# A change to a kernel

A Trainium2 kernel in raw Bass. Each change is traced through the code before it is run; then its result is given, and at the end why.

## The inputs

The reference program's inputs, by name, type and shape:

~~~text
x: float32 [3125, 256]
src: int32 [53125]
dst: int32 [53125]
edge_attr_4: float32 [53125, 4]
edge_attr_8: float32 [53125, 8]
node_vec1: float32 [3125, 1]
L0_gnn_W_sc0: float32 [64, 64]
L0_gnn_W_sc1: float32 [64, 64]
L0_gnn_W_lin1_0: float32 [64, 64]
L0_gnn_W_lin1_1: float32 [64, 64]
L0_gnn_fc_w0: float32 [8, 64]
L0_gnn_fc_w1: float32 [64, 256]
L0_gnn_W_lin2_0: float32 [128, 64]
L0_gnn_W_lin2_1: float32 [128, 64]
L0_ffn_gamma: float32 [256]
L0_ffn_beta: float32 [256]
L0_ffn_Wr: float32 [256, 8]
L0_ffn_br: float32 [8]
L0_ffn_W1: float32 [8, 256, 512]
L0_ffn_b1: float32 [8, 512]
L0_ffn_W2: float32 [8, 512, 256]
L0_ffn_b2: float32 [8, 256]
L1_gnn_W1: float32 [256, 256]
L1_gnn_a_src1: float32 [4, 64]
L1_gnn_a_dst1: float32 [4, 64]
L1_gnn_b1: float32 [256]
L1_gnn_W2: float32 [256, 256]
L1_gnn_a_src2: float32 [4, 64]
L1_gnn_a_dst2: float32 [4, 64]
L1_gnn_b2: float32 [256]
L1_gnn_W3: float32 [256, 256]
L1_gnn_a_src3: float32 [4, 64]
L1_gnn_a_dst3: float32 [4, 64]
L1_gnn_b3: float32 [256]
L1_ffn_W_gat: float32 [256, 16]
L1_ffn_att_src: float32 [4, 4]
L1_ffn_att_dst: float32 [4, 4]
L1_ffn_b_gat: float32 [16]
L1_ffn_ln_gamma: float32 [16]
L1_ffn_ln_beta: float32 [16]
L1_ffn_W1: float32 [4, 256, 512]
L1_ffn_b1: float32 [4, 512]
L1_ffn_W2: float32 [4, 512, 256]
L1_ffn_b2: float32 [4, 256]
L1_ffn_edge_index: int32 [2, 32768]
~~~

## The kernel

This version passes the check below. Parts that the changes do not touch are left out, as marked.

~~~python
import numpy as np
from contextlib import ExitStack
from collections import namedtuple
import concourse.bass as bass
from concourse import mybir
F32 = mybir.dt.float32
BF16 = mybir.dt.bfloat16
I32 = mybir.dt.int32
ALU = mybir.AluOpType
ACT = mybir.ActivationFunctionType
AX = mybir.AxisListType
ds = bass.ds
P = 128
N = 3125
D = 256
NB = -(-N // P)
NPAD = NB * P
SORT_G = 3
G = 4
LAG = 2
RING = 4
# ... lines 22 to 25 left out
def edge_plan(edges, width):
    step = 2 * SORT_G
    tiles = -(-(-(-edges // P)) // step) * step
# ... lines 29 to 32 left out
def serial(eng, sem, base=0):
    n = [0]
    def step(ins):
        ins.then_inc(sem, 1)
        n[0] += 1
        eng.wait_ge(sem, base + n[0])
    return step
def load_blocks(eng, regs, ap):
    eng.load(regs, ap)
    return [eng.snap(r, min_val=0, max_val=NB - 1) for r in regs]
class Scope:
# ... lines 44 to 53 left out
    def sb(self, name, shape, dt=F32):
        return self.ctx.enter_context(self.nc.sbuf_tensor(f"{self.name}_{name}", shape, dt))
    def ps(self, name, shape, dt=F32):
        return self.ctx.enter_context(self.nc.psum_tensor(f"{self.name}_{name}", shape, dt))
    def sem(self, name):
        self.used.append(self.nc.alloc_semaphore(f"{self.name}_{name}"))
        return self.used[-1]
    def sems(self, name, n):
        return [self.sem(f"{name}{i}") for i in range(n)]
def make_constants(nc, S):
    c = Constants(
        ident=S.sb("ident", [P, P]), ident_b=S.sb("ident_b", [P, P], BF16),
# ... lines 66 to 68 left out
    with Scope(nc, "const") as L:
        ramp_i = L.sb("ramp_i", [P, P], I32)
        part_i = L.sb("part_i", [P, 1], I32)
        made = L.sem("made")
# ... lines 73 to 91 left out
def sort_edges(nc, C, plan, tag, src, dst, attr, sorted_dram, block_of):
    T, KT, W, g = plan.tiles, plan.out, plan.width, SORT_G
    H = NB + 1
    with Scope(nc, f"sort{tag}") as L:
# ... lines 96 to 103 left out
        low = L.sb("low", [P, T], BF16)
        rec = L.sb("rec", [P, T * W])
        rec3 = rec[:, :].rearrange("p (t w) -> p t w", w=W)
# ... lines 107 to 177 left out
        with Scope(nc, f"base{tag}") as B:
# ... lines 179 to 189 left out
            bchain, tiles_made, roomy, excl, cmp, summed = (
# ... lines 191 to 233 left out
        oh2, blkT_made, blkT_copied, rows_made, snapped, counted, looked, added, placed, rec_ready, gate = (
# ... lines 235 to 237 left out
        n_it = T // (2 * g)
        with nc.Block() as block:
            @block.vector
            def _(dve):
                dve.sem_inc(placed, 1)
                with dve.Fori(0, n_it) as i:
                    for s in range(2):
# ... lines 245 to 255 left out
                        for q in range(g):
                            dve.wait_ge(looked, u * g + 2 * g)
                            last = nc.vector.scalar_tensor_tensor(
# ... lines 259 to 267 left out
            def _(act):
                with act.Fori(0, n_it) as i:
                    for s in range(2):
# ... lines 271 to 273 left out
                        nc.scalar.activation(rec_out[s][:, :], rec[:, ds(t * W, g * W)], ACT.Copy).then_inc(rec_ready, 1)
                        act.wait_ge(blkT_made, u + 1)
                        act.wait_ge(looked, u * g)
                        nc.scalar.activation(blkT[s][0:H, :], blkT_ps[s][0:H, 0:g * P], ACT.Copy).then_inc(blkT_copied, 1)
                        for q in range(g):
                            act.wait_ge(counted, u * g + q + g)
                            nc.scalar.activation(snap[s][0:H, q * P:(q + 1) * P], hist_ps[0:H, 0:P],
                                                 ACT.Copy).then_inc(snapped, 1)
            @block.tensor
            def _(pe):
                nc.tensor.matmul(hist_ps[0:H, 0:P], C.ident[0:H, 0:H], first[0:H, :],
                                 start=True, stop=False, skip_group_check=True).then_inc(counted, g)
                pe.sem_inc(looked, g)
# ... lines 287 to 315 left out
            def _(pool):
                with pool.Fori(0, n_it) as i:
                    for s in range(2):
                        u = i * 2 + s
                        pool.wait_ge(placed, u + 2)
                        nc.gpsimd.sem_inc(gate, 1)
                        pool.wait_ge(rec_ready, u + 1)
                        nc.gpsimd.sem_inc(gate, 1)
# ... lines 324 to 327 left out
                for s in range(2):
                    pool.wait_ge(sent[s], n_it * 16 * g)
def loads(eng, sem, pairs):
    for dst, src in pairs:
        eng.dma_start(dst, src).then_inc(sem, 16)
    return 16 * len(pairs)
class Edges:
    def __init__(self, S, tag, plan):
        KT, R = plan.out, plan.rows
        self.plan = plan
        self.src = S.sb(f"{tag}src", [P, KT], I32)
        self.low = S.sb(f"{tag}low", [P, KT])
# ... lines 340 to 349 left out
        self.rec3 = None
def prepare_edges(nc, C, E, tag, rec_dram, rec):
    KT, W, R = E.plan.out, E.plan.width, E.plan.rows
    E.rec3 = rec[:, :].rearrange("p (k w) -> p k w", w=W)
    with Scope(nc, f"prep{tag}") as L:
# ... lines 355 to 362 left out
        got, chain, turned, copied, ended = (L.sem(n) for n in ("got", "chain", "turned", "copied", "ended"))
        with nc.Block() as block:
            @block.sync
            def _(sp):
                by_tile = rec_dram.rearrange("(k r) w -> r k w", r=P)
                for k in range(0, KT, 8 * G):
                    n = min(8 * G, KT - k)
                    sp.dma_start(E.rec3[:, k:k + n, :], by_tile[:, k:k + n, :]).then_inc(got, 16)
            @block.tensor
            def _(pe):
                pe.wait_ge(got, 16 * -(-KT // (8 * G)))
                for q in range(G):
                    mm = nc.tensor.transpose(dst_ps[0:R, q * P:(q + 1) * P], E.rec3[:, q::G, 1], C.ident[:, :])
                mm.then_inc(turned, 1)
                pe.wait_ge(copied, 1)
                nc.tensor.transpose(ends_ps[0:4, 0:R], dst_s[0:R, 0:1].to_broadcast([R, 4]), C.ident[0:R, 0:R])
                nc.tensor.transpose(ends_ps[0:4, R:2 * R], dst_s[0:R, 511:512].to_broadcast([R, 4]),
                                    C.ident[0:R, 0:R]).then_inc(ended, 1)
            @block.vector
            def _(dve):
                link = serial(dve, chain)
                dve.wait_ge(got, 16 * -(-KT // (8 * G)))
# ... lines 385 to 392 left out
                link(nc.vector.tensor_copy(E.low[:, :], b_i[:, :]))
                link(nc.vector.tensor_scalar(b_f[:, :], E.rec3[:, :, 1], 0.0, 1024.0, ALU.min, ALU.mult))
                link(nc.vector.tensor_tensor(E.low[:, :], E.low[:, :], b_f[:, :], ALU.add))
                link(nc.vector.tensor_copy(E.low_b[:, :], E.low[:, :]))
                dve.wait_ge(turned, 1)
# ... lines 398 to 421 left out
def layer_norm(nc, tag, src, dst, width=D, eps=1e-5, scale=None, shift=None):
    with Scope(nc, f"ln{tag}") as L:
# ... lines 424 to 427 left out
        counted, var_ready, root, chain, normed = (
            L.sem(n) for n in ("counted", "var_ready", "root", "chain", "normed"))
        s6 = stats[:, :].rearrange("p (b t) -> p b t", t=6)
        with nc.Block() as block:
            @block.vector
            def _(dve):
                link = serial(dve, chain)
                with dve.Fori(0, NB) as b:
                    nc.vector.bn_stats(stats[:, ds(b * 6, 6)], src[:, ds(b * width, width)]).then_inc(counted, 1)
# ... lines 437 to 447 left out
                with dve.Fori(0, NB) as b:
                    nc.vector.tensor_scalar(dst[:, ds(b * width, width)], src[:, ds(b * width, width)],
                                            mean[:, ds(b, 1)], dev[:, ds(b, 1)],
                                            ALU.subtract, ALU.mult).then_inc(normed, 1)
                if scale is not None:
                    dve.wait_ge(normed, NB)
                    d3 = dst[:, :].rearrange("p (b d) -> p b d", d=width)
                    link(nc.vector.tensor_tensor(d3, d3, scale.unsqueeze(1).to_broadcast([P, NB, width]), ALU.mult))
                    link(nc.vector.tensor_tensor(d3, d3, shift.unsqueeze(1).to_broadcast([P, NB, width]), ALU.add))
            @block.scalar
            def _(act):
                act.wait_ge(var_ready, 1)
                nc.scalar.activation(dev[:, :], dev[:, :], ACT.Sqrt).then_inc(root, 1)
MUL = 64
def equivariant_layer(nc, C, S, a, E, block_of, x, table):
    KT = E.plan.out
# ... lines 464 to 470 stand in the diff
            w = M.sb("w", [MUL, 4 * MUL])
            xs = M.sb("xs", [P, D])
            xT = M.sb("xT", [MUL, 4 * P])
            row = [M.sb(f"row{s}", [P, D]) for s in range(2)]
            xT_ps = M.ps("xT_ps", [P, 512])
            o_ps = M.ps("o_ps", [P, 512])
            gate, ld, zed, split, turned, copied, made, owned, rowed, chain = (
                M.sem(n) for n in ("gate", "ld", "zed", "split", "turned", "copied", "made", "owned", "rowed", "chain"))
            stored = M.sems("stored", 2)
            with nc.Block() as block:
                @block.sync
                def _(sp):
                    loads(sp, ld, [(w[:, 0:64], a["L0_gnn_W_sc0"]), (w[:, 64:128], a["L0_gnn_W_lin1_0"]),
                                   (w[:, 128:192], a["L0_gnn_W_sc1"]), (w[:, 192:256], a["L0_gnn_W_lin1_1"]),
                                   (z[:, :], a["node_vec1"])])
                @block.vector
                def _(dve):
                    link = serial(dve, chain)
                    dve.wait_ge(ld, 80)
                    w3 = w[:, :].rearrange("p (g k v) -> p g k v", g=2, k=2)
                    link(nc.vector.tensor_scalar(w3[:, :, 0, :], w3[:, :, 0, :], float(np.float32(np.sin(np.pi / 8))),
                                                 None, ALU.mult))
                    nc.vector.tensor_scalar(z8[:, :], z[:, :], MUL ** -0.5, None, ALU.mult).then_inc(zed, 1)
                    dve.wait_ge(zed, 1)
# ... lines 495 to 502 stand in the diff
                    with dve.Fori(0, NB // 2) as i:
                        node(i * 2, 0, i * 2, i * 16)
                        node(i * 2 + 1, 1, i * 2 + 1, i * 16)
                    node(NB - 1, 0, NB - 1, 16 * (NB // 2))
                @block.scalar
                def _(act):
                    with act.Fori(0, NB) as b:
                        act.wait_ge(turned, b)
                        xb = xn[:, ds(b * D, D)]
                        nc.scalar.activation(xs[:, 0:MUL], xb[:, 0:MUL], ACT.Copy)
                        nc.scalar.activation(xs[:, MUL:D].rearrange("p (c u) -> p u c", c=3),
                                             xb[:, MUL:D].rearrange("p (u c) -> p u c", c=3), ACT.Copy).then_inc(split, 1)
                        act.wait_ge(turned, b + 1)
                        act.wait_ge(made, b)
                        nc.scalar.activation(xT[:, :], xT_ps[0:MUL, :], ACT.Copy).then_inc(copied, 1)
                @block.tensor
                def _(pe):
                    pe.wait_ge(ld, 80)
                    pe.wait_ge(zed, 1)
                    with pe.Fori(0, NB) as b:
                        pe.wait_ge(split, b + 1)
                        pe.wait_ge(copied, b)
                        pe.sem_inc(gate, 1)
                        for j in range(4):
                            mm = nc.tensor.transpose(xT_ps[0:MUL, j * P:(j + 1) * P], xs[:, j * MUL:(j + 1) * MUL],
                                                     C.ident[:, :])
                        mm.then_inc(turned, 1)
                        pe.wait_ge(copied, b + 1)
                        pe.wait_ge(rowed, b)
                        for j in range(4):
                            k = 0 if j == 0 else 2 * MUL
                            mm = nc.tensor.matmul(o_ps[:, j * P:(j + 1) * P], xT[:, j * P:(j + 1) * P],
                                                  w[:, k:k + 2 * MUL], start=True, stop=True)
                        mm.then_inc(made, 1)
                @block.gpsimd
                def _(pool):
                    def store(b, s, n):
                        pool.wait_ge(rowed, n + 1)
                        nc.gpsimd.dma_start(table[ds(b * P, P), 0:D], row[s][:, :]).then_inc(stored[s], 16)
                    with pool.Fori(0, NB // 2) as i:
                        store(i * 2, 0, i * 2)
                        store(i * 2 + 1, 1, i * 2 + 1)
                    store(NB - 1, 0, NB - 1)
                    pool.wait_ge(stored[0], 16 * (NB // 2 + 1))
                    pool.wait_ge(stored[1], 16 * (NB // 2))
# ... lines 548 to 560 stand in the diff
            hid_ps = M.ps("hid_ps", [P, 512])
            w_ps = [M.ps(f"w_ps{s}", [P, 1024]) for s in range(2)]
            sum_ps = [M.ps(f"sum_ps{s}", [P, 512]) for s in range(2)]
            ld, ready, chain, idxed, attred, turned, copied, hidden, silued, weighted = (
                M.sem(n) for n in ("ld", "ready", "chain", "idxed", "attred", "turned", "copied", "hidden", "silued",
# ... lines 566 to 588 stand in the diff
                                    got[s][:, t * D:(t + 1) * D], None, table[:, 0:D],
# ... lines 590 to 688 stand in the diff
                                    nc.tensor.matmul(o[:, (5 + c) * MUL:(6 + c) * MUL], lhs[1 + c], m[:, 4 * MUL:5 * MUL],
                                                     start=False, stop=False)
# ... lines 691 to 705 stand in the diff
                    w0, w1 = a["L0_gnn_W_lin2_0"], a["L0_gnn_W_lin2_1"]
                    loads(sp, ld, [(w2[0:64, 0:64], w0[64:128, :]), (w2[64:128, 0:64], w0[0:64, :]),
                                   (w2[0:64, 64:128], w1[64:128, :]), (w2[64:128, 64:128], w1[0:64, :])])
                @block.vector
                def _(dve):
                    dve.wait_ge(ld, 64)
                    k = float(np.float32(np.cos(np.pi / 8))) / np.sqrt(16.0) / np.sqrt(2.0 * MUL)
# ... lines 713 to 727 stand in the diff
                        act.wait_ge(turned, b)
                        sums = acc[:, ds(b * 512, 512)]
                        nc.scalar.activation(y[:, 0:2 * MUL], sums[:, 0:2 * MUL], ACT.Copy)
                        for g in range(2):
                            last = nc.scalar.activation(
                                y[:, 2 * MUL:].rearrange("p (c g u) -> p c g u", g=2, c=3)[:, :, g, :],
                                sums[:, (2 + 3 * g) * MUL:(5 + 3 * g) * MUL].rearrange("p (c u) -> p c u", c=3), ACT.Copy)
                        last.then_inc(taken, 1)
                        act.wait_ge(turned, b + 1)
                        act.wait_ge(made, b)
                        nc.scalar.activation(yT[:, :], yT_ps[:, :], ACT.Copy).then_inc(copied, 1)
                @block.tensor
                def _(pe):
                    pe.wait_ge(ready, 1)
                    pe.wait_ge(ld, 64)
                    with pe.Fori(0, NB) as b:
                        pe.wait_ge(taken, b + 1)
                        pe.wait_ge(copied, b)
                        for j in range(4):
                            mm = nc.tensor.transpose(yT_ps[:, j * P:(j + 1) * P], y[:, j * P:(j + 1) * P], C.ident[:, :])
                        mm.then_inc(turned, 1)
                        pe.wait_ge(copied, b + 1)
                        pe.wait_ge(mixed_s, b)
                        for j in range(4):
                            mm = nc.tensor.matmul(o_ps[:, j * MUL:(j + 1) * MUL], yT[:, j * P:(j + 1) * P],
                                                  w2[:, 0:MUL] if j == 0 else w2[:, MUL:], start=True, stop=True)
                        mm.then_inc(made, 1)
def broadcast_rows(ap):
    return ap.partition_broadcast(P)
def gating(nc, tag, logits, gates, n):
    with Scope(nc, f"gate{tag}") as L:
# ... lines 759 to 764 left out
        chain, expd, ready, ramped = L.sem("chain"), L.sem("expd"), L.sem("ready"), L.sem("ramped")
# ... lines 766 to 768 left out
        with nc.Block() as block:
# ... lines 770 to 774 left out
            def _(dve):
# ... lines 776 to 778 left out
                link(nc.vector.tensor_tensor(e3, ramp[:, :].unsqueeze(1).to_broadcast([P, n, n]),
                                             ramp[:, :].unsqueeze(2).to_broadcast([P, n, n]), ALU.is_lt))
                link(nc.vector.tensor_reduce(top[:, :], l3, AX.X, ALU.max))
                nc.vector.tensor_tensor(g3, l3, top[:, :].unsqueeze(2).to_broadcast([P, NB, n]),
                                        ALU.subtract).then_inc(ready, 1)
                for e in range(n):
                    for out, op in ((above, ALU.is_gt), (ties, ALU.is_equal)):
                        last = nc.vector.tensor_tensor(
                            out[:, :].rearrange("p (b e f) -> p b e f", e=n, f=n)[:, :, e, :], l3,
                            l3[:, :, e:e + 1].to_broadcast([P, NB, n]), op)
                link(last)
                t3 = ties[:, :].rearrange("p (b k) -> p b k", b=NB)
                link(nc.vector.tensor_tensor(t3, t3, early[:, :].unsqueeze(1).to_broadcast([P, NB, n * n]), ALU.mult))
# ... lines 792 to 799 left out
            def _(act):
                act.wait_ge(ready, 1)
                nc.scalar.activation(gates[:, :], gates[:, :], ACT.Exp).then_inc(expd, 1)
HID = 512
def experts(nc, C, tag, xn, x, n, a, w1, b1, w2, b2, wr=None, br=None, gates=None):
    KD, KH = D // P, HID // P
    with Scope(nc, f"moe{tag}") as L:
# ... lines 807 to 811 left out
        with Scope(nc, f"moet{tag}") as M:
            block_in = M.sb("block_in", [P, D])
            turned = M.sb("turned", [P, D])
# ... lines 815 to 818 left out
            ld, taken, flipped, copied, kept, routed, logged = (
                M.sem(s) for s in ("ld", "taken", "flipped", "copied", "kept", "routed", "logged"))
            with nc.Block() as block:
# ... lines 822 to 827 left out
                def _(act):
                    with act.Fori(0, NB) as b:
                        act.wait_ge(flipped, b)
                        nc.scalar.activation(block_in[:, :], xn[:, ds(b * D, D)], ACT.Copy).then_inc(taken, 1)
# ... lines 832 to 834 left out
                        nc.scalar.activation(turned[:, :], t_ps[:, 0:D], ACT.Copy).then_inc(copied, 1)
                @block.vector
                def _(dve):
                    with dve.Fori(0, NB) as b:
                        dve.wait_ge(copied, b + 1)
                        nc.vector.tensor_copy(xnT3[:, :, ds(b * P, P)],
                                              turned[:, :].rearrange("p (k n) -> p k n", k=KD)).then_inc(kept, 1)
# ... lines 842 to 846 left out
                def _(pe):
                    if wr is not None:
                        pe.wait_ge(ld, 16 * (KD + 1))
                    with pe.Fori(0, NB) as b:
                        pe.wait_ge(taken, b + 1)
# ... lines 852 to 862 left out
                        else:
                            pe.sem_inc(routed, 1)
        if wr is not None:
            gating(nc, tag, logits, gates, n)
        with Scope(nc, f"moeb{tag}") as M:
# ... lines 868 to 871 left out
            o_ps = M.ps("o_ps", [P, 512])
            ld, gate, taken, flipped, copied, made, added = (
                M.sem(s) for s in ("ld", "gate", "taken", "flipped", "copied", "made", "added"))
            with nc.Block() as block:
# ... lines 876 to 879 left out
                def _(act):
                    with act.Fori(0, NB) as b:
                        act.wait_ge(flipped, b)
                        nc.scalar.activation(g_in[:, :], gates[:, ds(b * n, n)], ACT.Copy).then_inc(taken, 1)
                        act.wait_ge(flipped, b + 1)
                        act.wait_ge(made, b)
                        nc.scalar.activation(gT[:, :], t_ps[0:n, 0:P], ACT.Copy).then_inc(copied, 1)
                @block.vector
                def _(dve):
                    with dve.Fori(0, NB) as b:
                        dve.wait_ge(made, b + 1)
                        xb = x[:, ds(b * D, D)]
                        nc.vector.tensor_tensor(xb, xb, o_ps[:, 0:D], ALU.add).then_inc(added, 1)
                @block.tensor
                def _(pe):
                    pe.wait_ge(ld, 16)
                    with pe.Fori(0, NB) as b:
                        pe.wait_ge(taken, b + 1)
                        pe.wait_ge(copied, b)
                        pe.sem_inc(gate, 1)
                        nc.tensor.transpose(t_ps[0:n, 0:P], g_in[:, :], C.ident[:, :]).then_inc(flipped, 1)
                        pe.wait_ge(copied, b + 1)
                        pe.wait_ge(added, b)
                        pe.sem_inc(gate, 1)
                        nc.tensor.matmul(o_ps[:, 0:D], gT[:, :], b2_s[:, :], start=True, stop=True).then_inc(made, 1)
        BG = 5
        NG = BG * P
        groups = NB // BG
        half = NG // 2
        with Scope(nc, f"moee{tag}") as M:
# ... lines 910 to 915 left out
            gelued, up, down, added, done = (
                M.sem(s) for s in ("gelued", "up", "down", "added", "done"))
            ld = M.sems("ld", 2)
            per = groups * KH * 2
            with nc.Block() as block:
# ... lines 921 to 988 left out
                def _(dve):
                    dve.sem_inc(added, 1)
                    with dve.Fori(0, n // 2) as i:
                        for s in range(2):
                            for b in range(NB):
# ... lines 994 to 997 left out
                                xb = x[:, b * D:(b + 1) * D]
# ... lines 999 to 1001 left out
def turned_one_hots(nc, C, tag, E, columns, out_dram):
    KT = E.plan.out
    with Scope(nc, f"oht{tag}") as L:
# ... lines 1005 to 1008 left out
        n_it = KT // (2 * G)
# ... lines 1010 to 1045 left out
def segment_softmax(nc, C, tag, E, scores):
    KT, R = E.plan.out, E.plan.rows
    with Scope(nc, f"seg{tag}") as L:
# ... lines 1049 to 1055 left out
        runs = L.sb("runs", [4, 2 * P])
        carry = L.sb("carry", [P, 8])
        with Scope(nc, f"sega{tag}") as M:
            e_ps = M.ps("e_ps", [P, 2048])
            small = M.ps("small", [P, 512])
            with nc.Block() as block:
                @block.vector
                def _(dve):
# ... lines 1064 to 1083 left out
                    for k, out in ((0, E.out_first), (4, E.out_last)):
                        for h in range(4):
                            part = peak[0:R, h * 512:(h + 1) * 512]
                            last = nc.vector.scalar_tensor_tensor(part, out[0:R, :], carry[0:R, k + h:k + h + 1], part,
# ... lines 1088 to 1122 left out
def gat_layer(nc, C, S, a, n, E, block_of, h_in, acc, table, oht_src, oht_dst):
    KT, DW = E.plan.out, D + 4
    with Scope(nc, f"gat{n}") as L:
# ... lines 1126 to 1128 left out
        with Scope(nc, f"gatn{n}") as M:
# ... lines 1130 to 1138 left out
            o_ps = M.ps("o_ps", [P, 512])
            ld, chain, ready, taken, flipped, copied, made, rowed = (
                M.sem(s) for s in ("ld", "chain", "ready", "taken", "flipped", "copied", "made", "rowed"))
            stored = M.sems("stored", 2)
            with nc.Block() as block:
# ... lines 1144 to 1158 left out
                def _(dve):
# ... lines 1160 to 1162 left out
                    for k in range(2):
                        last = nc.vector.tensor_tensor(p4[:, k, :, :], w3[:, k, 0:D].unsqueeze(1).to_broadcast([P, 2, D]),
                                                       att[:, :].rearrange("p (g f) -> p g f", g=2), ALU.mult)
                    link(last)
                    for k in range(2):
                        last = nc.vector.tensor_reduce(
# ... lines 1169 to 1210 left out
        with Scope(nc, f"gats{n}") as M:
# ... lines 1212 to 1218 left out
            looked, chosen, multed, reduced, summed = (
                M.sem(s) for s in ("looked", "chosen", "multed", "reduced", "summed"))
            came = M.sems("came", 2)
            n_it = KT // (2 * G)
# ... lines 1223 to 1276 left out
        with Scope(nc, f"gata{n}") as M:
            idx = [M.sb(f"idx{s}", [P, G], I32) for s in range(RING)]
            got = [M.sb(f"got{s}", [P, G * D]) for s in range(RING)]
            msg = [M.sb(f"msg{s}", [P, G * DW]) for s in range(RING)]
            pick = [M.sb(f"pick{s}", [P, G * P]) for s in range(RING)]
            sum_ps = [M.ps(f"sum_ps{s}", [P, 512]) for s in range(LAG * G)]
            idxed, gate, weighed, copied, summed, added, cleared = (
                M.sem(s) for s in ("idxed", "gate", "weighed", "copied", "summed", "added", "cleared"))
            arrived = M.sems("arrived", RING)
            n_it = KT // (RING * G)
            with nc.Block() as block:
# ... lines 1288 to 1310 left out
                def _(dve):
                    blk_regs = [dve.alloc_register(f"gata{n}_blk{t}") for t in range(G)]
# ... lines 1313 to 1327 left out
                    def step(u, s, arrivals, more=True):
                        blks = load_blocks(dve, blk_regs, block_of[0:1, ds(u * G, G)])
                        f = (s + LAG) % RING
                        if more:
                            choose(u + LAG, f)
                            dve.wait_ge(arrived[f], arrivals)
                        for t in range(G):
                            if more:
                                last = weigh(u + LAG, f, t)
                            if t == 0:
                                dve.wait_ge(summed, u + RING + 1)
                            take(u, s, t, blks[t])
                        if more:
                            last.then_inc(weighed, 1)
# ... lines 1342 to 1345 left out
                    for u in range(LAG):
                        choose(u, u)
                        dve.wait_ge(arrived[u], 16 * G)
                        for t in range(G):
                            last = weigh(u, u, t)
# ... lines 1351 to 1369 left out
def gat_output(nc, a, n, acc, h, x):
    DW = D + 4
    with Scope(nc, f"gato{n}") as L:
# ... lines 1373 to 1375 left out
        ld, chain, squares, root = L.sem("ld"), L.sem("chain"), L.sem("squares"), L.sem("root")
# ... lines 1377 to 1379 left out
        with nc.Block() as block:
# ... lines 1381 to 1384 left out
            def _(dve):
# ... lines 1386 to 1388 left out
                for hd in range(4):
                    c = slice(hd * 64, (hd + 1) * 64)
                    last = nc.vector.tensor_tensor(h3[:, :, c], a3[:, :, c], i3[:, :, hd:hd + 1].to_broadcast([P, NB, 64]),
# ... lines 1392 to 1412 left out
def router(nc, C, S, a, E, block_of, xn, table, oht_dst, gates):
    KT, F = E.plan.out, 20
# ... lines 1415 to 1425 left out
            o_ps = M.ps("o_ps", [P, 512])
            ld, chain, taken, flipped, copied, made, kept, ready, stored = (
                M.sem(s) for s in ("ld", "chain", "taken", "flipped", "copied", "made", "kept", "ready", "stored"))
# ... lines 1429 to 1478 left out
        msg = L.sb("msg", [P, KT * F])
# ... lines 1480 to 1485 left out
            idxed, gate, looked, taken = (M.sem(s) for s in ("idxed", "gate", "looked", "taken"))
            arrived, came = M.sems("arrived", 2), M.sems("came", 2)
# ... lines 1488 to 1594 left out
            ld, chain = M.sem("ld"), M.sem("chain")
# ... lines 1596 to 1629 left out
        zeroed, got = L.sem("zeroed"), L.sem("got")
# ... lines 1631 to 1652 left out
GNN = edge_plan(53125 + 625, 16)
# ... lines 1654 to 1656 left out
        C = make_constants(nc, S)
# ... lines 1658 to 1665 left out
        block_of = S.sb("block_of", [1, GNN.out], I32)
# ... lines 1667 to 1709 left out
        ld = L.sem("ld")
# ... lines 1711 to 1722 left out
    src, dst = a.pop("src"), a.pop("dst")
# ... lines 1724 to 1727 left out
    attr = np.zeros((GNN.tiles * P, GNN.width), np.float32)
# ... lines 1729 to 1748 left out
~~~

## The check

Each version is built for the chip and then run in the instruction-level simulator with its race detector on. The run must end, and the outputs must be finite and agree with the reference within bounds. A version can fail by a data race, a semaphore race, a deadlock, NaN or inf, wrong values, a read of memory that it has not written, or a refusal by the build. The simulator fills memory that was never written with NaN and refuses most reads of bytes that still belong to an earlier tile.

## Change 1, to the kernel above

~~~diff
--- before.py
+++ after.py
@@ -464,7 +464,6 @@
     with Scope(nc, "eq") as L:
         z = L.sb("z", [P, NB])
         z8 = L.sb("z8", [P, NB])
-        own = L.sb("own", [P, NB * D])
         with Scope(nc, "eqn") as M:
             xn = M.sb("xn", [P, NB * D])
             layer_norm(nc, "eq", x, xn)
@@ -495,8 +494,12 @@
                     def node(b, s, n, before):
                         dve.wait_ge(made, n + 1)
                         o3 = o_ps[:, :].rearrange("p (j k v) -> p j k v", j=4, k=2)
-                        nc.vector.tensor_scalar(own[:, ds(b * D, D)].rearrange("p (j v) -> p j v", j=4),
-                                                o3[:, :, 0, :], z8[:, ds(b, 1)], None, ALU.mult).then_inc(owned, 1)
+                        xb = x[:, ds(b * D, D)]
+                        nc.vector.scalar_tensor_tensor(xb[:, 0:MUL], o3[:, 0, 0, :], z8[:, ds(b, 1)], xb[:, 0:MUL],
+                                                       ALU.mult, ALU.add)
+                        x3 = xb[:, MUL:].rearrange("p (u c) -> p c u", c=3)
+                        nc.vector.scalar_tensor_tensor(x3, o3[:, 1:4, 0, :], z8[:, ds(b, 1)], x3, ALU.mult,
+                                                       ALU.add).then_inc(owned, 1)
                         dve.wait_ge(stored[s], before)
                         nc.vector.tensor_scalar(row[s][:, :].rearrange("p (j v) -> p j v", j=4),
                                                 o3[:, :, 1, :], z8[:, ds(b, 1)], None, ALU.mult).then_inc(rowed, 1)
@@ -548,13 +551,13 @@
         acc = L.sb("acc", [P, NB * 512])
         with Scope(nc, "eqe") as M:
             fc0 = M.sb("fc0", [G * 8, G * MUL])
-            fc1 = M.sb("fc1", [MUL, 4 * MUL])
-            idx = [M.sb(f"idx{s}", [P, G], I32) for s in range(2)]
-            got = [M.sb(f"got{s}", [P, G * D]) for s in range(2)]
+            fc1 = M.sb("fc1", [2 * MUL, 4 * MUL])
+            idx = [M.sb(f"idx{s}", [P, G], I32) for s in range(RING)]
+            got = [M.sb(f"got{s}", [P, G * D]) for s in range(RING)]
             attr = [M.sb(f"attr{s}", [P, G * 8]) for s in range(2)]
             attrT = M.sb("attrT", [G * 8, P])
-            hid = M.sb("hid", [MUL, G * P])
-            pick = M.sb("pick", [P, G * P])
+            hid = [M.sb(f"hid{s}", [2 * MUL, G * MUL]) for s in range(2)]
+            pick = [M.sb(f"pick{s}", [P, G * P]) for s in range(2)]
             picks = [M.sb(f"picks{s}", [P, G * 4 * P]) for s in range(2)]
             msg = [M.sb(f"msg{s}", [P, G * 512]) for s in range(2)]
             small_ps = M.ps("small_ps", [P, 512])
@@ -566,23 +569,35 @@
                                    "weighted"))
             picked, scaled, messaged, summed, added, gate, cleared = (
                 M.sem(n) for n in ("picked", "scaled", "messaged", "summed", "added", "gate", "cleared"))
-            arrived = M.sems("arrived", 2)
-            n_it = KT // (2 * G)
+            arrived = M.sems("arrived", RING)
+            V = KT // G
+            n_it = V // RING
+            AHEAD = 4
+            def steps(eng, step):
+                for u in range(-AHEAD, 0):
+                    step(u, u % RING, u // RING)
+                with eng.Fori(0, n_it - 1) as i:
+                    for s in range(RING):
+                        step(i * RING + s, s, i)
+                for s in range(RING):
+                    step(V - RING + s, s, n_it - 1)
+            def there(v):
+                return not isinstance(v, int) or 0 <= v < V
+            def after(eng, sem, count):
+                if not isinstance(count, int) or count > 0:
+                    eng.wait_ge(sem, count)
             with nc.Block() as block:
                 @block.sync
                 def _(sp):
                     sp.wait_ge(cleared, 2)
                     loads(sp, ld, [(fc0[8 * t:8 * t + 8, MUL * t:MUL * t + MUL], a["L0_gnn_fc_w0"]) for t in range(G)]
-                          + [(fc1[:, :], a["L0_gnn_fc_w1"])])
+                          + [(fc1[k * MUL:(k + 1) * MUL, :], a["L0_gnn_fc_w1"]) for k in range(2)])
                 @block.gpsimd
                 def _(pool):
                     nc.gpsimd.memset(fc0[:, :], 0.0).then_inc(cleared, 1)
                     with pool.Fori(0, n_it) as i:
-                        for s in range(2):
-                            u = i * 2 + s
-                            pool.wait_ge(messaged, u * G)
-                            nc.gpsimd.tensor_copy(idx[s][:, :], E.src[:, ds(u * G, G)]).then_inc(idxed, 1)
-                            pool.wait_ge(idxed, u + 1)
+                        for s in range(RING):
+                            pool.wait_ge(idxed, i * RING + s + 1)
                             nc.gpsimd.sem_inc(gate, 1)
                             for t in range(G):
                                 nc.gpsimd.indirect_dma_start(
@@ -590,99 +605,96 @@
                                     bass.IndirectOffsetOnAxis(ap=idx[s][:, t:t + 1], axis=0)).then_inc(arrived[s], 16)
                 @block.vector
                 def _(dve):
+                    blk_regs = [dve.alloc_register(f"eqe_blk{t}") for t in range(G)]
                     link = serial(dve, chain)
                     nc.vector.memset(acc[:, :], 0.0).then_inc(cleared, 1)
-                    dve.sem_inc(messaged, G)
                     dve.wait_ge(cleared, 2)
-                    dve.wait_ge(ld, 16 * (G + 1))
+                    dve.wait_ge(ld, 16 * (G + 2))
                     link(nc.vector.tensor_scalar(fc1[:, :], fc1[:, :], MUL ** -0.5, None, ALU.mult))
                     nc.vector.tensor_scalar(fc1[:, 3 * MUL:], fc1[:, 3 * MUL:], 3 ** -0.5, None,
                                             ALU.mult).then_inc(ready, 1)
                     dve.wait_ge(ready, 1)
-                    with dve.Fori(0, n_it) as i:
-                        for s in range(2):
-                            u = i * 2 + s
-                            blks = [dve.value_load(block_of[0:1, ds(u * G + t, 1)], min_val=0, max_val=NB - 1)
-                                    for t in range(G)]
-                            dve.wait_ge(scaled, u)
+                    def message(v, s, t):
+                        src = got[s][:, t * D:(t + 1) * D]
+                        w = w_ps[s % 2][:, t * D:(t + 1) * D]
+                        out = msg[s % 2][:, t * 512:(t + 1) * 512].rearrange("p (g f) -> p g f", g=2)
+                        nc.vector.tensor_tensor(out[:, :, 0:MUL], w[:, 0:2 * MUL].rearrange("p (g u) -> p g u", g=2),
+                                                src[:, 0:MUL].unsqueeze(1).to_broadcast([P, 2, MUL]), ALU.mult)
+                        nc.vector.tensor_tensor(
+                            out[:, :, MUL:].rearrange("p g (c u) -> p g c u", c=3),
+                            w[:, 2 * MUL:].rearrange("p (g u) -> p g u", g=2).unsqueeze(2).to_broadcast([P, 2, 3, MUL]),
+                            src[:, MUL:].rearrange("p (c u) -> p c u", c=3).unsqueeze(1).to_broadcast([P, 2, 3, MUL]),
+                            ALU.mult).then_inc(messaged, 1)
+                    def step(u, s, i):
+                        if there(u):
+                            blks = load_blocks(dve, blk_regs, block_of[0:1, ds(u * G, G)])
+                        if there(u + 2):
+                            after(dve, scaled, u + 1)
                             nc.vector.tensor_tensor(
-                                pick[:, :].rearrange("p (t d) -> p t d", t=G),
+                                pick[s % 2][:, :].rearrange("p (t d) -> p t d", t=G),
                                 C.ramp[:, :].unsqueeze(1).to_broadcast([P, G, P]),
-                                E.low[:, ds(u * G, G)].unsqueeze(2).to_broadcast([P, G, P]),
+                                E.low[:, ds((u + 2) * G, G)].unsqueeze(2).to_broadcast([P, G, P]),
                                 ALU.is_equal).then_inc(picked, 1)
-                            dve.wait_ge(arrived[s], (i + 1) * (16 * G))
-                            dve.wait_ge(weighted, u + 1)
-                            for t in range(G):
-                                src = got[s][:, t * D:(t + 1) * D]
-                                w = w_ps[s][:, t * D:(t + 1) * D]
-                                out = msg[s][:, t * 512:(t + 1) * 512].rearrange("p (g f) -> p g f", g=2)
-                                dve.wait_ge(summed, u * G)
-                                nc.vector.tensor_tensor(out[:, :, 0:MUL], w[:, 0:2 * MUL].rearrange("p (g u) -> p g u", g=2),
-                                                        src[:, 0:MUL].unsqueeze(1).to_broadcast([P, 2, MUL]), ALU.mult)
-                                nc.vector.tensor_tensor(
-                                    out[:, :, MUL:].rearrange("p g (c u) -> p g c u", c=3),
-                                    w[:, 2 * MUL:].rearrange("p (g u) -> p g u", g=2).unsqueeze(2).to_broadcast([P, 2, 3, MUL]),
-                                    src[:, MUL:].rearrange("p (c u) -> p c u", c=3).unsqueeze(1).to_broadcast([P, 2, 3, MUL]),
-                                    ALU.mult).then_inc(messaged, 1)
-                            for t in range(G):
-                                dve.wait_ge(summed, u * G + t + 1 + G)
-                                dve.wait_ge(added, u * G + t)
+                        if there(u + 1):
+                            s1 = (s + 1) % RING
+                            dve.wait_ge(arrived[s1], (i + (1 + (s + 1) // RING)) * (16 * G))
+                            dve.wait_ge(weighted, u + 2)
+                            after(dve, summed, (u + 1) * G)
+                        for t in range(G):
+                            if there(u + 1):
+                                message(u + 1, s1, t)
+                            if there(u):
+                                dve.wait_ge(summed, u * G + (t + 1 + G))
+                                dve.wait_ge(added, u * G + (t + 2))
                                 dst = acc[:, ds(blks[t] * 512, 512)]
                                 nc.vector.tensor_tensor(dst, dst, sum_ps[t % 2][:, :], ALU.add).then_inc(added, 1)
+                    dve.sem_inc(added, 2)
+                    steps(dve, step)
                 @block.scalar
                 def _(act):
-                    with act.Fori(0, n_it) as i:
-                        for s in range(2):
-                            u = i * 2 + s
-                            act.wait_ge(turned, u)
-                            nc.scalar.activation(attr[s][:, :].rearrange("p (t f) -> p t f", t=G),
-                                                 E.rec3[:, ds(u * G, G), 6:14], ACT.Copy).then_inc(attred, 1)
-                            act.wait_ge(turned, u + 1)
-                            act.wait_ge(hidden, u)
+                    def step(u, s, i):
+                        if there(u + 2):
+                            act.wait_ge(hidden, u + 3)
+                            after(act, weighted, u + 1)
+                            nc.scalar.activation(hid[s % 2][:, :], hid_ps[:, 0:G * MUL], ACT.Silu,
+                                                 scale=8 ** -0.5).then_inc(silued, 1)
+                        if there(u + 3):
+                            act.wait_ge(turned, u + 4)
+                            after(act, hidden, u + 3)
                             nc.scalar.activation(attrT[:, :], small_ps[0:G * 8, 0:P], ACT.Copy).then_inc(copied, 1)
-                            act.wait_ge(hidden, u + 1)
-                            act.wait_ge(weighted, u)
-                            nc.scalar.activation(hid[:, :], hid_ps[0:MUL, :], ACT.Silu, scale=8 ** -0.5).then_inc(silued, 1)
-                            act.wait_ge(picked, u + 1)
-                            act.wait_ge(summed, u * G)
+                        if there(u + 1):
+                            act.wait_ge(picked, u + 2)
+                            after(act, summed, (u + 1) * G)
                             for t in range(G):
                                 for c in range(4):
                                     k = (t * 4 + c) * P
-                                    last = nc.scalar.activation(picks[s][:, k:k + P], pick[:, t * P:(t + 1) * P], ACT.Copy,
-                                                                scale=E.rec3[:, ds(u * G + t, 1), 2 + c])
+                                    last = nc.scalar.activation(
+                                        picks[(s + 1) % 2][:, k:k + P], pick[(s + 1) % 2][:, t * P:(t + 1) * P], ACT.Copy,
+                                        scale=E.rec3[:, ds((u + 1) * G + t, 1), 2 + c])
                             last.then_inc(scaled, 1)
+                        if there(u + 4):
+                            after(act, turned, u + 3)
+                            nc.scalar.activation(attr[s % 2][:, :].rearrange("p (t f) -> p t f", t=G),
+                                                 E.rec3[:, ds((u + 4) * G, G), 6:14], ACT.Copy).then_inc(attred, 1)
+                            after(act, messaged, (u + 1) * G)
+                            nc.scalar.activation(idx[s][:, :], E.src[:, ds((u + 4) * G, G)], ACT.Copy).then_inc(idxed, 1)
+                    steps(act, step)
                 @block.tensor
                 def _(pe):
-                    pe.sem_inc(summed, G)
-                    pe.wait_ge(ready, 1)
-                    pe.wait_ge(ld, 16 * (G + 1))
-                    with pe.Fori(0, n_it) as i:
-                        for s in range(2):
-                            u = i * 2 + s
-                            pe.wait_ge(attred, u + 1)
-                            pe.wait_ge(copied, u)
-                            nc.tensor.transpose(small_ps[0:G * 8, 0:P], attr[s][:, :], C.ident[:, :]).then_inc(turned, 1)
-                            pe.wait_ge(copied, u + 1)
-                            pe.wait_ge(silued, u)
-                            for t in range(G):
-                                mm = nc.tensor.matmul(hid_ps[0:MUL, t * P:(t + 1) * P], fc0[:, t * MUL:(t + 1) * MUL],
-                                                      attrT[:, :], start=True, stop=True)
-                            mm.then_inc(hidden, 1)
-                            pe.wait_ge(silued, u + 1)
-                            pe.wait_ge(messaged, u * G)
-                            for t in range(G):
-                                mm = nc.tensor.matmul(w_ps[s][:, t * D:(t + 1) * D], hid[:, t * P:(t + 1) * P], fc1[:, :],
-                                                      start=True, stop=True)
-                            mm.then_inc(weighted, 1)
+                    def step(u, s, i):
+                        if there(u + 3):
+                            pe.wait_ge(attred, u + 4)
+                            after(pe, copied, u + 3)
+                            nc.tensor.transpose(small_ps[0:G * 8, 0:P], attr[(s + 3) % 2][:, :],
+                                                C.ident[:, :]).then_inc(turned, 1)
+                        if there(u):
                             pe.wait_ge(scaled, u + 1)
-                            for t in range(G):
-                                pe.wait_ge(messaged, u * G + t + 1 + G)
-                                if s == 0 and t < 2:
-                                    pe.wait_ge(added, i * (2 * G) + max(t - 1, 0))
-                                else:
-                                    pe.wait_ge(added, u * G + t - 1)
-                                lhs = [picks[s][:, (t * 4 + c) * P:(t * 4 + c + 1) * P] for c in range(4)]
-                                m = msg[s][:, t * 512:(t + 1) * 512]
+                        for t in range(G):
+                            if there(u):
+                                pe.wait_ge(messaged, u * G + (t + 1))
+                                pe.wait_ge(added, u * G + (t + 1))
+                                lhs = [picks[s % 2][:, (t * 4 + c) * P:(t * 4 + c + 1) * P] for c in range(4)]
+                                m = msg[s % 2][:, t * 512:(t + 1) * 512]
                                 o = sum_ps[t % 2]
                                 nc.tensor.matmul(o[:, MUL:5 * MUL], lhs[0], m[:, 0:4 * MUL], start=True, stop=False)
                                 for c in range(3):
@@ -691,15 +703,36 @@
                                     mm = nc.tensor.matmul(o[:, 0:MUL], lhs[1 + c], m[:, (5 + c) * MUL:(6 + c) * MUL],
                                                           start=False, stop=c == 2)
                                 mm.then_inc(summed, 1)
+                            if there(u + 2):
+                                if t == 0:
+                                    pe.wait_ge(silued, u + 3)
+                                if t % 2 == 0:
+                                    after(pe, messaged, u * G + (t + 2))
+                                half = slice(t % 2 * MUL, (t % 2 + 1) * MUL)
+                                mm = nc.tensor.matmul(w_ps[s % 2][:, t * D:(t + 1) * D],
+                                                      hid[s % 2][half, t // 2 * P:(t // 2 + 1) * P], fc1[half, :],
+                                                      start=True, stop=True)
+                        if there(u + 2):
+                            mm.then_inc(weighted, 1)
+                        if there(u + 3):
+                            pe.wait_ge(copied, u + 4)
+                            after(pe, silued, u + 3)
+                            for k in range(2):
+                                mm = nc.tensor.matmul(hid_ps[:, k * P:(k + 1) * P], fc0[:, k * P:(k + 1) * P],
+                                                      attrT[:, :], start=True, stop=True)
+                            mm.then_inc(hidden, 1)
+                    pe.sem_inc(summed, G)
+                    pe.wait_ge(ready, 1)
+                    pe.wait_ge(ld, 16 * (G + 2))
+                    steps(pe, step)
         with Scope(nc, "eqo") as M:
             w2 = M.sb("w2", [P, 2 * MUL])
             y = M.sb("y", [P, 512])
             yT = M.sb("yT", [P, 512])
-            mixed = M.sb("mixed", [P, D])
             yT_ps = M.ps("yT_ps", [P, 512])
             o_ps = M.ps("o_ps", [P, 512])
-            ld, ready, taken, turned, copied, made, mixed_s, outed = (
-                M.sem(n) for n in ("ld", "ready", "taken", "turned", "copied", "made", "mixed_s", "outed"))
+            ld, ready, taken, turned, copied, made, mixed_s = (
+                M.sem(n) for n in ("ld", "ready", "taken", "turned", "copied", "made", "mixed_s"))
             with nc.Block() as block:
                 @block.sync
                 def _(sp):
@@ -713,15 +746,12 @@
                     nc.vector.tensor_scalar(w2[:, :], w2[:, :], float(k), None, ALU.mult).then_inc(ready, 1)
                     with dve.Fori(0, NB) as b:
                         dve.wait_ge(made, b + 1)
-                        nc.vector.scalar_tensor_tensor(mixed[:, :], o_ps[:, 0:D], z[:, ds(b, 1)], own[:, ds(b * D, D)],
-                                                       ALU.mult, ALU.add).then_inc(mixed_s, 1)
-                        dve.wait_ge(mixed_s, b + 1)
                         xb = x[:, ds(b * D, D)]
-                        nc.vector.tensor_tensor(xb[:, 0:MUL], xb[:, 0:MUL], mixed[:, 0:MUL], ALU.add)
-                        x3 = xb[:, MUL:].rearrange("p (u c) -> p u c", c=3)
-                        nc.vector.tensor_tensor(x3, x3, mixed[:, MUL:].rearrange("p (c u) -> p u c", c=3),
-                                                ALU.add).then_inc(outed, 1)
-                        dve.wait_ge(outed, b + 1)
+                        nc.vector.scalar_tensor_tensor(xb[:, 0:MUL], o_ps[:, 0:MUL], z[:, ds(b, 1)], xb[:, 0:MUL],
+                                                       ALU.mult, ALU.add)
+                        x3 = xb[:, MUL:].rearrange("p (u c) -> p c u", c=3)
+                        nc.vector.scalar_tensor_tensor(x3, o_ps[:, MUL:D].rearrange("p (c u) -> p c u", c=3),
+                                                       z[:, ds(b, 1)], x3, ALU.mult, ALU.add).then_inc(mixed_s, 1)
                 @block.scalar
                 def _(act):
                     with act.Fori(0, NB) as b:
~~~

### Trace

1. Hunks in order.
 - `own` (SBUF) goes.
 - `node` adds `o*z8` into `x` through two `scalar_tensor_tensor` instructions; semaphores `owned`, `rowed`.
 - Buffers: `fc1` becomes 128 rows; `idx` and `got` get four slots; `hid` and `pick` get two.
 - `steps`, `there` and `after` are new, with u from -4.
 - Sync loads `fc1` twice. Pool gathers, on `idxed`, `arrived[4]`.
 - Vector: `pick` for u+2, messages for u+1, adds for u.
 - Scalar: silu for u+2, `attrT` for u+3, `picks` for u+1, `attr` and `idx` for u+4.
 - Tensor: transpose u+3, sums u, `w_ps` u+2, `hid_ps` u+3.
 - `eqo`: `mixed` and `outed` go, and `x` is updated from `o_ps` directly.

2. `node`. Is each operand shape right? `o3[:, 1:4, 0, :]` is [P,3,64]. `x3` as `p c u` is [P,3,64] over the same 192 columns. The first instruction covers columns 0:64, so the two are disjoint. Each has one PSUM tensor input (`o3`), an SBUF second input and an SBUF scalar `z8`, which is legal for VectorE. `z8` is guarded by `dve.wait_ge(zed, 1)`. `layer_norm` has already read `x` in an earlier block. Tensor rewrites `o_ps` after `rowed >= b`, raised by the third reader; the Trainium skill's PSUM page calls the VectorE queue strict FIFO. The sum x + own + o*z is the old one, regrouped.

3. Space. `own` frees 25600 bytes per partition. `got` adds 8192, `pick` 2048, `idx` 32; `hid` stays 2048 in total and `fc1` keeps its row length. The net use falls. PSUM is 1+1+4+2 = 8 banks.

4. Loads. The list is four `fc0` pieces plus two `fc1` halves: 6*16 = 96 = `16 * (G + 2)`, waited for by vector and tensor. The `fc0` memset precedes the loads through `cleared >= 2`, one increment from pool and one from vector. Both `fc1` halves are written before scaling, and tensor waits for `ready`.

5. Hidden layout. Does `hid` hold what the weight matmul expects? `fc0[:, k*P:(k+1)*P]` has the columns of tiles 2k and 2k+1, so the output is 64 rows for each and 128 edge columns at `k*P`. The reader takes half `t % 2` and block `t // 2`. For t=3 that is rows 64:128, columns 128:256, which is tile 3. `fc1[half, :]` starts at the same partition and holds the same weights.

6. Prologue.
 - u=-4: scalar fills `attr[0]`, `idx[0]`; `idxed`=1.
 - u=-3: tensor needs `attred` 1, transposes, needs `copied` 1. Scalar needs `turned` 1 and copies. Tensor writes `hid_ps`, `hidden`=1. Scalar then fills `attr[1]`, `idx[1]`.
 - u=-2: scalar needs `hidden` 1 and silus into `hid[0]`. Tensor needs `attred` 2 and `copied` 1, then `silued` 1, and writes `w_ps[0]`, `weighted`=1. Vector picks group 0 into `pick[0]`.
 - u=-1: s=3, i=-1, s1=0. The arrival wait is (-1+2)*64 = 64, and `weighted` >= 1; messages of group 0 run. Scalar makes `picks[0]` on `picked` >= 1.
 - u=0: tensor needs `scaled` 1, `messaged` 1, `added` 1 (preset 2), and sums.
 Every wait is fed by an earlier stage.

7. A middle trip, u=5: s=1, i=1. Vector needs `scaled` 6 before overwriting `pick[1]`, so group 5 has been consumed. s1=2 waits `arrived[2]` >= 128, the second round. `weighted` >= 7 means group 6. `summed` >= 24 is preset 4 plus groups 0 to 4, so `msg[0]` is free of group 4. Adds wait `summed` 20+t+5 and `added` 20+t+2, so the previous add into `acc` has completed. Tensor's sum at index n=20+t needs `added` >= n+1, which is adds through n-2, the last user of `sum_ps[t % 2]`.

8. Is there a cycle between vector and tensor? Vector step u needs `weighted` u+2, from tensor step u-1. That step needs messages u-1, adds no later than its own group's, and `silued` u+2 from scalar step u-1. Scalar step u-1 needs `hidden` u+2 (tensor step u-2), `turned` u+3 (start of tensor step u-1), `picked` u+1 and `messaged` u*G (vector step u-2). All point backwards, except those within one step: silu before the weight matmuls, sums and adds in turn, and the handshake transpose, copy, hidden matmul, which runs in that order on both sides. No deadlock.

9. PSUM reuse. Is `w_ps[s % 2]` overwritten for u+2 while vector still reads group u? Slices 0 and 1 share a bank, and t=0 waits `messaged` >= u*G+2; t=2 waits u*G+4. Whole banks are therefore released before the write. `hid_ps` is rewritten after `silued` u+3, `small_ps` after `copied` u+3.

10. SBUF reuse. `hid[s % 2]` for u+2 waits `weighted` >= u+1, group u read. `attrT` for u+3 waits `hidden` >= u+3. `attr[s % 2]` for u+4 waits `turned` >= u+3. `picks` for u+1 waits `summed` >= (u+1)*G. `idx[s]` for u+4 waits `messaged` >= (u+1)*G, and those messages themselves waited for the gathers. Pool refills `got[s]` after that `idxed`, so both the index and the data slot are free. The indices are below 3200, exact through ScalarE's FP32.

11. Arrival counts. Could another DMA fill `arrived[s]` early? Four gathers share it, and the wait is for all 64. The next four on that slot start only after the messages of this round, hence no mixing.

12. Last trips. The loop ends at u = V-5, whose u+4 is V-1. The tail runs V-4 to V-1 with `there` cutting stages. At V-1 only sums and adds remain, and neither `s1` nor `mm` is used stale. Pool gathers n_it*RING groups. The divisibility of `KT` by 16 is in a left-out line, though `gata` divides by `RING * G` as well.

13. Row tiles. Weight matmuls for t=0 and t=1 use rows 0:64 and 64:128 and write one bank. In steady state the full 128-row sums of t=1 lie between them. At u=-2 and u=-1 `there(u)` is false, so they are adjacent with no wait. The Trainium skill's PSUM page says different row tiles may not access one bank at once, and that the chip raises a collision. The columns are disjoint (0:256, 256:512) and both instructions are on one engine. Whether the check models this is not shown, so it stays a risk rather than a closed line.

14. `eqo`. Two `scalar_tensor_tensor` instructions read `o_ps` and update disjoint parts of `x`. The second raises `mixed_s`, tensor waits `mixed_s >= b`, and different b touch different columns. Shapes are [P,64] in the first and [P,3,64] in the second, on all sides. `outed` has no remaining user.

15. Weighing. Counts, slots and the end trips agree. The riskiest new access under semaphores is the `w_ps` overwrite, closed by `after(pe, messaged, u * G + (t + 2))`. What stays open includes the adjacent row-tile pair in the prologue, which would show as a PSUM bank conflict if modelled. The forecast is a pass.

Verdict before the run: it passes the check (chance of passing: 77 in 100).

### Result

The version failed with a data race.

~~~text
PsumBankConflict: PSUM bank conflict (core 0): PE WRITE(eqe_w_ps0) and the earlier PE WRITE(eqe_w_ps0) both use PSUM bank 2, partitions 0-31, and nothing orders them: the earlier instruction is PE instruction #2737 and engine PE is only synchronized with PE instructions through #2735. PSUM collision: two Tensor Engine matmuls from different row tiles (stationary operands at SBUF partitions 0 and 64, tiling mode 64x128) write the same PSUM bank quadrant (partitions 0-127 and 0-127) without ordering. The PE array runs different row tiles of one tiling mode concurrently; on trn2 this is NRT error 1004 (PSUM_COLLISION) at 4 or more fp32 columns per matmul and silently wrong sums at 1-2 columns.
Prior Instruction I-2567 :  PE Matmult wait:S[eqe_silued]>=1 out=[dt.float32@eqe_w_ps0_set:[[1024, 128], [1, 256]]] in=[dt.float32@eqe_fc1_set:[[256, 64], [1, 256]], dt.float32@eqe_hid0_set:[[256, 64], [1, 128]]] start_tensor_calc=True stop_tensor_calc=True tile_size=(64, 128) tile_position=(0, 0) 
Current Instruction I-2568 :  PE Matmult out=[dt.float32@eqe_w_ps0_set+256:[[1024, 128], [1, 256]]] in=[dt.float32@eqe_fc1_set+16384:[[256, 64], [1, 256]], dt.float32@eqe_hid0_set+16384:[[256, 64], [1, 128]]] start_tensor_calc=True stop_tensor_calc=True tile_size=(64, 128) tile_position=(64, 0) 
~~~

## Trying a fix

Step 13 found this pair: `eqe_silued >= 1` on I-2567 places it at u=-2, with I-2568 (PE #2737) next in bank 2, row tiles 0 and 64, PE synchronized only through #2735. Each row tile needs its own bank, which also covers u=-1 and steady state, with matching `messaged` releases.

~~~diff
--- before.py
+++ after.py
@@ -582,4 +582,7 @@
                 for s in range(RING):
                     step(V - RING + s, s, n_it - 1)
+            def weight_columns(t):
+                k = t % 2 * 2 + t // 2
+                return slice(k * D, (k + 1) * D)
             def there(v):
                 return not isinstance(v, int) or 0 <= v < V
@@ -617,5 +620,5 @@
                     def message(v, s, t):
                         src = got[s][:, t * D:(t + 1) * D]
-                        w = w_ps[s % 2][:, t * D:(t + 1) * D]
+                        w = w_ps[s % 2][:, weight_columns(t)]
                         out = msg[s % 2][:, t * 512:(t + 1) * 512].rearrange("p (g f) -> p g f", g=2)
                         nc.vector.tensor_tensor(out[:, :, 0:MUL], w[:, 0:2 * MUL].rearrange("p (g u) -> p g u", g=2),
@@ -707,8 +710,8 @@
                                 if t == 0:
                                     pe.wait_ge(silued, u + 3)
-                                if t % 2 == 0:
-                                    after(pe, messaged, u * G + (t + 2))
+                                if t < 2:
+                                    after(pe, messaged, u * G + (t + 3))
                                 half = slice(t % 2 * MUL, (t % 2 + 1) * MUL)
-                                mm = nc.tensor.matmul(w_ps[s % 2][:, t * D:(t + 1) * D],
+                                mm = nc.tensor.matmul(w_ps[s % 2][:, weight_columns(t)],
                                                       hid[s % 2][half, t // 2 * P:(t // 2 + 1) * P], fc1[half, :],
                                                       start=True, stop=True)
~~~

Tiles 0 and 2 now use row tile 0 and the first bank, tiles 1 and 3 row tile 64 and the second. The banks are free after messages 2 and 3 of group u, hence counts u*G+3 and u*G+4. Vector issues those messages in step u-1, needing only sums of group u-1, so no cycle appears. Space is unchanged. The remaining risk is a second fault hidden behind this early stop. Chance of passing: 85 in 100.

The patched version passed the check.

The run confirms that one row tile per bank of `w_ps` removes the conflict; it was not made on a chip. The patch cures the fault and keeps both row tiles, but t = 0 now waits for u * G + 3 messages, not u * G + 2, and the wait for u * G + 4 moves from t = 2 to t = 1.

Corrections: "(PE #2737)" belongs to I-2567, since "the earlier instruction is PE instruction #2737". "needs its own bank" is too strong: a semaphore wait for the first matmul's completion before the second would also order them. "needing only sums" is false, as those messages also wait for `arrived`, `weighted` and `scaled`.

## Why change 1 failed

The deciding rule is in the message and in the Trainium skill's PSUM page: different row tiles may not write one bank quadrant concurrently, and software must order them. Before the change `hid` and `fc1` had 64 rows, so every weight matmul used the row tile at partition 0.

A chip would be harmed: that page measured error 1004 at 4 or more fp32 columns per matmul, and each has 256 here.

The trace in hindsight. Step 13 left the pair as a risk because "both instructions are on one engine" and "Whether the check models this is not shown". The first is no defence: the rule for different row tiles concerns two TensorE writes. The second passed over the check's own words, which count a data race as a failure and name no exemption for one engine.

Step 15 then forecast a pass with the pair open. The printed loop makes it unconditional: at u = -2 `there(u)` is false and no wait stands between the t = 0 and t = 1 matmuls, and t = 2 and t = 3 repeat the pattern in the second bank.

Step 5 checked that `hid` and `fc1` start at the same partition, but not what the start at 64 does beside the t = 0 matmul. The patched version left the hidden layout alone and passed, so that layout was sound; the placement of the outputs was not.

To carry over. When a change makes matmuls start their stationary operands at different partitions, and so use different row tiles, list each PE matmul's row tile and PSUM bank in issue order, the prologue included where intervening work is skipped. Two writes from different row tiles of one tiling mode to one bank quadrant with no ordering are a fault even on one engine and at disjoint columns.
